# Final normalisation of the first groups moved behind the last expert tile, with the result read-back reordered on the sync queue

A Trainium2 kernel in raw Bass, reviewed for correctness before it was run.

## The reference

~~~python
import numpy as np
import jax
import jax.numpy as jnp
def _softmax(x, axis=-1):
    return jax.nn.softmax(x, axis=axis)
def _gelu(x):
    return jax.nn.gelu(x, approximate=True)
def _silu(x):
    return jax.nn.silu(x)
def _sigmoid(x):
    return jax.nn.sigmoid(x)
def _layernorm(x, axis=-1, eps=1e-05):
    m = jnp.mean(x, axis=axis, keepdims=True)
    v = jnp.var(x, axis=axis, keepdims=True)
    return (x - m) / jnp.sqrt(v + eps)
def _scatter_add(tgt, idx, src, axis=0):
    return tgt.at[idx].add(src)
def _segment_sum(src, seg, n):
    return jax.ops.segment_sum(src, seg, n)
kernel_name = 'mk_decoder_postln_d1_seqx_r8_62f7e4'
def setup_inputs(seed: int=0):
    np.random.seed(seed)
    _w = jnp.asarray
    def _rec_inputs():
        import jax
        import jax.numpy as jnp
        _rk = jax.random.key(seed)
        x = -0.0005847 + 1 * jax.random.normal(jax.random.fold_in(_rk, 1), (32, 128, 128), jnp.float32)
        _lenS = 128 - jax.random.randint(jax.random.fold_in(_rk, 7), (32,), 0, max(1, 128 // 4) + 1, jnp.int32)
        _lenS2 = 128 - jax.random.randint(jax.random.fold_in(_rk, 8), (32,), 0, max(1, 128 // 4) + 1, jnp.int32)
        _ctx_1024P = jax.random.normal(jax.random.fold_in(_rk, 11), (32, 16, 128), jnp.float32)
        _ctx_1024c = jax.random.dirichlet(jax.random.fold_in(_rk, 511), 0.3 * jnp.ones((16,), jnp.float32), (32, 128))
        _ctx_1024t = jnp.einsum('bsk,bkd->bsd', _ctx_1024c, _ctx_1024P)
        _ctx_1024t = _ctx_1024t * jax.lax.rsqrt(jnp.mean(jnp.square(_ctx_1024t)) + 1e-12) * 0.953939
        ctx_1024 = 2.81802e-05 + 1.00001 * (_ctx_1024t + 0.3 * jax.random.normal(jax.random.fold_in(_rk, 611), (32, 128, 128), jnp.float32))
        _validS = jnp.arange(128)[None, :] < _lenS[:, None]
        _validS2 = jnp.arange(128)[None, :] < _lenS2[:, None]
        _causal = jnp.tril(jnp.ones((128, 128), dtype=bool))
        mask_BxS2_ik1 = jnp.where(jnp.broadcast_to(_validS2[:, :], (32, 128)), 1, 0).astype(jnp.int32)
        return (x, ctx_1024, mask_BxS2_ik1)
    x, ctx_1024, mask_BxS2_ik1 = _rec_inputs()
    def _L0_attn_setup():
        import jax, jax.numpy as jnp
        import numpy as np
        B, N, D = (4, 256, 128)
        H, HD = (8, 64)
        FF = 512
        ETA = 0.1
        DT = 0.01
        GAMMA_FLOOR = 0.1
        EPS = 1e-05
        def layernorm(x, g, b):
            m = jnp.mean(x, -1, keepdims=True)
            v = jnp.var(x, -1, keepdims=True)
            return (x - m) * jax.lax.rsqrt(v + EPS) * g + b
        def _cf_scan(d):
            dT = jnp.swapaxes(d, 0, 1)
            def step(c, di):
                a = di - 1.0 / c
                return (a, a)
            _, rest = jax.lax.scan(step, dT[0], dT[1:])
            return jnp.swapaxes(jnp.concatenate([dT[:1], rest], 0), 0, 1)
        def bk_core_diag(V, gamma):
            d = jax.lax.complex(V + 2.0, -gamma)
            a = _cf_scan(d)
            b = _cf_scan(d[:, ::-1])[:, ::-1]
            G = 1.0 / (a + b - d)
            return jnp.stack([G.real, G.imag], axis=-1)
        def hebbian_scan(q, k, v, gamma):
            qT = jnp.transpose(q, (1, 0, 2, 3))
            kT = jnp.transpose(k, (1, 0, 2, 3))
            vT = jnp.transpose(v, (1, 0, 2, 3))
            gT = jnp.swapaxes(gamma, 0, 1)
            W0 = jnp.zeros((q.shape[0], H, HD, HD), dtype=q.dtype)
            def step(W, inp):
                q_t, k_t, v_t, g_t = inp
                decay = jnp.exp(-g_t * DT)[:, None, None, None]
                W = decay * W + ETA * (k_t[..., :, None] * v_t[..., None, :])
                o = jnp.einsum('bhd,bhde->bhe', q_t, W)
                return (W, o)
            _, outs = jax.lax.scan(step, W0, (qT, kT, vT, gT))
            return jnp.transpose(outs, (1, 0, 2, 3)).reshape(q.shape[0], q.shape[1], H * HD)
        key = jax.random.key(seed)
        ks = jax.random.split(key, 12)
        s = lambda fan: 1.0 / np.sqrt(fan)
        return {'x': jax.random.normal(ks[0], (B, N, D), jnp.float32), 'ln1_g': jnp.ones((D,), jnp.float32), 'ln1_b': jnp.zeros((D,), jnp.float32), 'ln2_g': jnp.ones((D,), jnp.float32), 'ln2_b': jnp.zeros((D,), jnp.float32), 'ln3_g': jnp.ones((D,), jnp.float32), 'ln3_b': jnp.zeros((D,), jnp.float32), 'w_pot': jax.random.normal(ks[1], (D, 2), jnp.float32) * s(D), 'b_pot': jnp.zeros((2,), jnp.float32), 'w_bk': jax.random.normal(ks[2], (2, D), jnp.float32) * s(2), 'b_bk': jnp.zeros((D,), jnp.float32), 'w_qkv': jax.random.normal(ks[3], (D, 3 * H * HD), jnp.float32) * s(D), 'b_qkv': jnp.zeros((3 * H * HD,), jnp.float32), 'w_out': jax.random.normal(ks[4], (H * HD, D), jnp.float32) * s(H * HD), 'b_out': jnp.zeros((D,), jnp.float32), 'w_ff1': jax.random.normal(ks[5], (D, FF), jnp.float32) * s(D), 'b_ff1': jnp.zeros((FF,), jnp.float32), 'w_ff2': jax.random.normal(ks[6], (FF, D), jnp.float32) * s(FF), 'b_ff2': jnp.zeros((D,), jnp.float32)}
    _L0_attn_all = _L0_attn_setup()
    _L0_attn_in = {k: v for k, v in _L0_attn_all.items() if k in ('ln1_g', 'ln1_b', 'ln2_g', 'ln2_b', 'ln3_g', 'ln3_b', 'w_pot', 'b_pot', 'w_bk', 'b_bk', 'w_qkv', 'b_qkv', 'w_out', 'b_out', 'w_ff1', 'b_ff1', 'w_ff2', 'b_ff2')}
    del _L0_attn_all
    def _L0_xattn_setup():
        import jax, jax.numpy as jnp
        import numpy as np
        DIM = 128
        NUM_HEADS = 16
        HEAD_DIM = DIM // NUM_HEADS
        SCALE = HEAD_DIM ** (-0.5)
        def _split_heads(x):
            B, L, _ = x.shape
            return x.reshape(B, L, NUM_HEADS, HEAD_DIM).transpose(0, 2, 1, 3)
        key = jax.random.key(seed)
        ks = jax.random.split(key, 12)
        B, Q, S = (4, 900, 512)
        inp = {'query_vectors': jax.random.normal(ks[0], (B, Q, DIM), jnp.float32), 'key_input_flatten': jax.random.normal(ks[1], (B, S, DIM), jnp.float32), 'value_input_flatten': jax.random.normal(ks[2], (B, S, DIM), jnp.float32), 'attention_mask': jax.random.randint(ks[3], (B, S), 0, 2, jnp.int32), 'Wq': jax.random.normal(ks[4], (DIM, DIM), jnp.float32) * 0.02, 'bq': jnp.zeros((DIM,), jnp.float32), 'Wk': jax.random.normal(ks[5], (DIM, DIM), jnp.float32) * 0.02, 'bk': jnp.zeros((DIM,), jnp.float32), 'Wv': jax.random.normal(ks[6], (DIM, DIM), jnp.float32) * 0.02, 'bv': jnp.zeros((DIM,), jnp.float32), 'Wo': jax.random.normal(ks[7], (DIM, DIM), jnp.float32) * 0.02, 'bo': jnp.zeros((DIM,), jnp.float32)}
        return inp
    _L0_xattn_all = _L0_xattn_setup()
    _L0_xattn_in = {k: v for k, v in _L0_xattn_all.items() if k in ('Wq', 'bq', 'Wk', 'bk', 'Wv', 'bv', 'Wo', 'bo')}
    del _L0_xattn_all
    def _L0_ffn_setup():
        import jax, jax.numpy as jnp
        import numpy as np
        B, S, H, M, E, K = (4, 256, 128, 512, 8, 2)
        key = jax.random.key(seed)
        ks = jax.random.split(key, 6)
        x = jax.random.normal(ks[0], (B, S, H), dtype=jnp.float32)
        Wr = jax.random.normal(ks[1], (E, H), dtype=jnp.float32) * (1.0 / np.sqrt(H))
        W1 = jax.random.normal(ks[2], (E, M, H), dtype=jnp.float32) * np.sqrt(2.0 / (H + M))
        b1 = jax.random.normal(ks[3], (E, M), dtype=jnp.float32) * 1e-06
        W2 = jax.random.normal(ks[4], (E, H, M), dtype=jnp.float32) * np.sqrt(2.0 / (H + M))
        b2 = jax.random.normal(ks[5], (E, H), dtype=jnp.float32) * 1e-06
        return {'x': x, 'Wr': Wr, 'W1': W1, 'b1': b1, 'W2': W2, 'b2': b2}
    _L0_ffn_all = _L0_ffn_setup()
    _L0_ffn_in = {k: v for k, v in _L0_ffn_all.items() if k in ('Wr', 'W1', 'b1', 'W2', 'b2')}
    del _L0_ffn_all
    return {'x': x, 'ctx_1024': ctx_1024, 'mask_BxS2_ik1': mask_BxS2_ik1, 'L0_attn_ln1_g': _L0_attn_in['ln1_g'], 'L0_attn_ln1_b': _L0_attn_in['ln1_b'], 'L0_attn_ln2_g': _L0_attn_in['ln2_g'], 'L0_attn_ln2_b': _L0_attn_in['ln2_b'], 'L0_attn_ln3_g': _L0_attn_in['ln3_g'], 'L0_attn_ln3_b': _L0_attn_in['ln3_b'], 'L0_attn_w_pot': _L0_attn_in['w_pot'], 'L0_attn_b_pot': _L0_attn_in['b_pot'], 'L0_attn_w_bk': _L0_attn_in['w_bk'], 'L0_attn_b_bk': _L0_attn_in['b_bk'], 'L0_attn_w_qkv': _L0_attn_in['w_qkv'], 'L0_attn_b_qkv': _L0_attn_in['b_qkv'], 'L0_attn_w_out': _L0_attn_in['w_out'], 'L0_attn_b_out': _L0_attn_in['b_out'], 'L0_attn_w_ff1': _L0_attn_in['w_ff1'], 'L0_attn_b_ff1': _L0_attn_in['b_ff1'], 'L0_attn_w_ff2': _L0_attn_in['w_ff2'], 'L0_attn_b_ff2': _L0_attn_in['b_ff2'], 'L0_xattn_Wq': _L0_xattn_in['Wq'], 'L0_xattn_bq': _L0_xattn_in['bq'], 'L0_xattn_Wk': _L0_xattn_in['Wk'], 'L0_xattn_bk': _L0_xattn_in['bk'], 'L0_xattn_Wv': _L0_xattn_in['Wv'], 'L0_xattn_bv': _L0_xattn_in['bv'], 'L0_xattn_Wo': _L0_xattn_in['Wo'], 'L0_xattn_bo': _L0_xattn_in['bo'], 'L0_ffn_Wr': _L0_ffn_in['Wr'], 'L0_ffn_W1': _L0_ffn_in['W1'], 'L0_ffn_b1': _L0_ffn_in['b1'], 'L0_ffn_W2': _L0_ffn_in['W2'], 'L0_ffn_b2': _L0_ffn_in['b2']}
def reference(x, ctx_1024, mask_BxS2_ik1, L0_attn_ln1_g, L0_attn_ln1_b, L0_attn_ln2_g, L0_attn_ln2_b, L0_attn_ln3_g, L0_attn_ln3_b, L0_attn_w_pot, L0_attn_b_pot, L0_attn_w_bk, L0_attn_b_bk, L0_attn_w_qkv, L0_attn_b_qkv, L0_attn_w_out, L0_attn_b_out, L0_attn_w_ff1, L0_attn_b_ff1, L0_attn_w_ff2, L0_attn_b_ff2, L0_xattn_Wq, L0_xattn_bq, L0_xattn_Wk, L0_xattn_bk, L0_xattn_Wv, L0_xattn_bv, L0_xattn_Wo, L0_xattn_bo, L0_ffn_Wr, L0_ffn_W1, L0_ffn_b1, L0_ffn_W2, L0_ffn_b2):
    import jax
    import jax.numpy as jnp
    def _L0_attn_ref(x, ln1_g, ln1_b, ln2_g, ln2_b, ln3_g, ln3_b, w_pot, b_pot, w_bk, b_bk, w_qkv, b_qkv, w_out, b_out, w_ff1, b_ff1, w_ff2, b_ff2):
        import jax, jax.numpy as jnp
        import numpy as np
        B, N, D = (4, 256, 128)
        H, HD = (8, 64)
        FF = 512
        ETA = 0.1
        DT = 0.01
        GAMMA_FLOOR = 0.1
        EPS = 1e-05
        def layernorm(x, g, b):
            m = jnp.mean(x, -1, keepdims=True)
            v = jnp.var(x, -1, keepdims=True)
            return (x - m) * jax.lax.rsqrt(v + EPS) * g + b
        def _cf_scan(d):
            dT = jnp.swapaxes(d, 0, 1)
            def step(c, di):
                a = di - 1.0 / c
                return (a, a)
            _, rest = jax.lax.scan(step, dT[0], dT[1:])
            return jnp.swapaxes(jnp.concatenate([dT[:1], rest], 0), 0, 1)
        def bk_core_diag(V, gamma):
            d = jax.lax.complex(V + 2.0, -gamma)
            a = _cf_scan(d)
            b = _cf_scan(d[:, ::-1])[:, ::-1]
            G = 1.0 / (a + b - d)
            return jnp.stack([G.real, G.imag], axis=-1)
        def hebbian_scan(q, k, v, gamma):
            qT = jnp.transpose(q, (1, 0, 2, 3))
            kT = jnp.transpose(k, (1, 0, 2, 3))
            vT = jnp.transpose(v, (1, 0, 2, 3))
            gT = jnp.swapaxes(gamma, 0, 1)
            W0 = jnp.zeros((q.shape[0], H, HD, HD), dtype=q.dtype)
            def step(W, inp):
                q_t, k_t, v_t, g_t = inp
                decay = jnp.exp(-g_t * DT)[:, None, None, None]
                W = decay * W + ETA * (k_t[..., :, None] * v_t[..., None, :])
                o = jnp.einsum('bhd,bhde->bhe', q_t, W)
                return (W, o)
            _, outs = jax.lax.scan(step, W0, (qT, kT, vT, gT))
            return jnp.transpose(outs, (1, 0, 2, 3)).reshape(q.shape[0], q.shape[1], H * HD)
        b, n, d = x.shape
        xn1 = layernorm(x, ln1_g, ln1_b)
        pot = xn1 @ w_pot + b_pot
        V = pot[..., 0]
        gamma = jax.nn.softplus(pot[..., 1]) + GAMMA_FLOOR
        bk_features = bk_core_diag(V, gamma)
        x = x + bk_features @ w_bk + b_bk
        xn2 = layernorm(x, ln2_g, ln2_b)
        qkv = (xn2 @ w_qkv + b_qkv).reshape(b, n, 3, H, HD)
        q, k, v = (qkv[:, :, 0], qkv[:, :, 1], qkv[:, :, 2])
        heb = hebbian_scan(q, k, v, gamma)
        x = x + heb @ w_out + b_out
        xn3 = layernorm(x, ln3_g, ln3_b)
        x = x + jax.nn.gelu(xn3 @ w_ff1 + b_ff1) @ w_ff2 + b_ff2
        return x
    def _L0_xattn_ref(query_vectors, key_input_flatten, value_input_flatten, attention_mask, Wq, bq, Wk, bk, Wv, bv, Wo, bo):
        import jax, jax.numpy as jnp
        import numpy as np
        DIM = 128
        NUM_HEADS = 16
        HEAD_DIM = DIM // NUM_HEADS
        SCALE = HEAD_DIM ** (-0.5)
        def _split_heads(x):
            B, L, _ = x.shape
            return x.reshape(B, L, NUM_HEADS, HEAD_DIM).transpose(0, 2, 1, 3)
        B, Q, D = query_vectors.shape
        q = _split_heads(query_vectors @ Wq.T + bq) * SCALE
        k = _split_heads(key_input_flatten @ Wk.T + bk)
        v = _split_heads(value_input_flatten @ Wv.T + bv)
        scores = jnp.einsum('bhqd,bhsd->bhqs', q, k)
        scores = scores + attention_mask.astype(scores.dtype)[:, None, None, :] * -100.0
        probs = jax.nn.softmax(scores, axis=-1)
        ctx = jnp.einsum('bhqs,bhsd->bhqd', probs, v)
        ctx = ctx.transpose(0, 2, 1, 3).reshape(B, Q, D)
        return ctx @ Wo.T + bo
    def _L0_ffn_ref(x, Wr, W1, b1, W2, b2):
        import jax, jax.numpy as jnp
        import numpy as np
        B, S, H, M, E, K = (4, 256, 128, 512, 8, 2)
        logits = jnp.einsum('bsh,eh->bse', x, Wr)
        probs = jax.nn.softmax(logits, axis=-1)
        top_v, top_i = jax.lax.top_k(probs, K)
        top_v = top_v / jnp.sum(top_v, axis=-1, keepdims=True)
        out = jnp.zeros_like(x)
        for e in range(E):
            w_e = jnp.sum(jnp.where(top_i == e, top_v, 0.0), axis=-1)
            h = jnp.einsum('bsh,mh->bsm', x, W1[e]) + b1[e]
            h = jax.nn.gelu(h, approximate=False)
            y = jnp.einsum('bsm,hm->bsh', h, W2[e]) + b2[e]
            out = out + y * w_e[..., None]
        return out
    x = _layernorm(x + _L0_attn_ref(x, L0_attn_ln1_g, L0_attn_ln1_b, L0_attn_ln2_g, L0_attn_ln2_b, L0_attn_ln3_g, L0_attn_ln3_b, L0_attn_w_pot, L0_attn_b_pot, L0_attn_w_bk, L0_attn_b_bk, L0_attn_w_qkv, L0_attn_b_qkv, L0_attn_w_out, L0_attn_b_out, L0_attn_w_ff1, L0_attn_b_ff1, L0_attn_w_ff2, L0_attn_b_ff2), axis=-1)
    x = _layernorm(x + _L0_xattn_ref(x, ctx_1024, ctx_1024, mask_BxS2_ik1, L0_xattn_Wq, L0_xattn_bq, L0_xattn_Wk, L0_xattn_bk, L0_xattn_Wv, L0_xattn_bv, L0_xattn_Wo, L0_xattn_bo), axis=-1)
    x = _layernorm(x + _L0_ffn_ref(x, L0_ffn_Wr, L0_ffn_W1, L0_ffn_b1, L0_ffn_W2, L0_ffn_b2), axis=-1)
    return x
_drawn_inputs = setup_inputs
def setup_inputs(seed=0):
    import zlib
    import numpy as np
    out = dict(_drawn_inputs(seed))
    spreads = {'L0_attn_ln1_g': (1.0, 0.2),
     'L0_attn_ln1_b': (0.0, 0.1),
     'L0_attn_ln2_g': (1.0, 0.2),
     'L0_attn_ln2_b': (0.0, 0.1),
     'L0_attn_ln3_g': (1.0, 0.2),
     'L0_attn_ln3_b': (0.0, 0.268),
     'L0_attn_b_pot': (0.0, 0.1),
     'L0_attn_b_bk': (0.0, 0.1),
     'L0_attn_b_qkv': (0.0, 0.1),
     'L0_attn_b_out': (0.0, 0.1),
     'L0_attn_b_ff1': (0.0, 0.27),
     'L0_attn_b_ff2': (0.0, 0.1),
     'L0_xattn_bq': (0.0, 0.8),
     'L0_xattn_bk': (0.0, 2.0),
     'L0_xattn_bv': (0.0, 0.1),
     'L0_xattn_bo': (0.0, 0.1)}
    factors = {'L0_xattn_Wq': 7.667, 'L0_xattn_Wk': 7.659, 'L0_ffn_b1': 64.0, 'L0_ffn_b2': 64.0}
    for name, (base, spread) in spreads.items():
        noise = np.random.default_rng([zlib.crc32(name.encode()), seed]).standard_normal(out[name].shape)
        drawn = base * np.exp(spread * noise) if base else spread * noise
        out[name] = jnp.asarray(drawn.astype(out[name].dtype))
    for name, factor in factors.items():
        out[name] = (out[name] * factor).astype(out[name].dtype)
    return out
~~~

## The kernel before

This version passed the check below.

Parts that the change does not touch are left out, as marked.

~~~python
from contextlib import ExitStack
import math
import numpy as np
import concourse.bass as bass
from concourse import mybir
F32 = mybir.dt.float32
BF16 = mybir.dt.bfloat16
U32 = mybir.dt.uint32
F32R = mybir.dt.float32r
I32 = mybir.dt.int32
ALU = mybir.AluOpType
ACT = mybir.ActivationFunctionType
AX = mybir.AxisListType
P = 128
SEQS = 32
T = 4
G = SEQS // T
GT = T * P
HEADS, HD = 8, 64
PAIRS = HEADS // 2
XH, XD = 16, 8
XC = XH // 4
FF = 512
FC = FF // P
EXP = 8
TOPK = 2
AG = 6
TILES = SEQS * TOPK + EXP - 1
TA = AG * T * TOPK - EXP + 1
TB = TILES - TA
EARLY = AG * T * TOPK + EXP - 1
REGION = (SEQS + EXP) * P
SEGS = 2 * EXP
YBUFS = 8
ROWS = 15
W1B = 8
BACK_AT = 66
EARLY_NORMS, NORMS_AT = 3, 60
HX = 6
RW = P + 4
HOME, GATE = P, P + 1
PADS = 2 * EXP - 1
ETA, DT, GAMMA_FLOOR, EPS = 0.1, 0.01, 0.1, 1e-5
XSCALE = XD ** -0.5
MASKED = -100.0
CL = 8
CN = P // CL
FAR = 1.0e5
AHEAD = (["decay", "xh2T"] + [f"{n}{p}" for p in range(PAIRS) for n in ("q", "k")]
         + [f"v{t}" for t in range(T)]
         + ["at0r0", "at0r1", "at1r0", "at1r1", "hpv0", "at2r0", "at2r1", "hpv1", "wo0",
            "at3r0", "at3r1", "hpv2", "wo1", "hpv3", "wo2", "wo3", "kf", "cv", "xh3T"])
def four(name):
    return [f"{name}i{i}" for i in range(4)]
def pair(name):
    return [f"{name}r{r}" for r in range(2)]
JOBS = (
    "ff1c0 ff1c1 ff1c2 ff1c3 ks0 ks1 ks2 ks3 xh2T ff2t0 ff2t1 ff2t2 ff2t3 decay k0 q0 xaT q1 qf k1 q2 "
    "qs0 qs1 qs2 qs3 k2 mx0i0 mx0i1 mx0i2 mx0i3 q3 v0 k3 mT0 mx1i0 mx1i1 mx1i2 mx1i3 v1 st0i0 st0i1 "
    "st0i2 st0i3 v2 mT1 mx2i0 mx2i1 mx2i2 mx2i3 xpv0 st1i0 st1i1 st1i2 st1i3 ctT0 v3 mT2 mx3i0 mx3i1 "
    "mx3i2 mx3i3 xpv1 st2i0 st2i1 st2i2 st2i3 ctT1 at0r0 at0r1 mT3 xpv2 st3i0 st3i1 st3i2 st3i3 at1r0 "
    "at1r1 ctT2 hpv0 xpv3 at2r0 at2r1 ctT3 wo0 hpv1 cxT at3r0 at3r1 xo0 xo1 xo2 xo3 wo1 hpv2 hpv3 wo2 "
    "xbT wo3 rl kf cv xh3T rank "
).split()
NB = 8
BANK = dict(zip(JOBS, map(int, ("76145237646505246103134502746105437261075432145671430567346021753416752013456214"
                            "17254206176306451035274"))))
NTH = {name: sum(BANK[m] == BANK[name] for m in JOBS[:n]) for n, name in enumerate(JOBS)}
PER_GROUP = [sum(1 for b in BANK.values() if b == n) for n in range(NB)]
BANK_FIRST = {name: n % NB for n, name in enumerate(AHEAD)}
BANK_FIRST.update((name, BANK[name]) for name in ("kf", "cv", "xh3T"))
NTH_FIRST = {name: sum(BANK_FIRST[m] == BANK_FIRST[name] for m in AHEAD[:n]) for n, name in enumerate(AHEAD)}
FIRST = [sum(BANK_FIRST[m] == n for m in AHEAD) for n in range(NB)]
LAST_JOBS = (
    "ff1c0 ff1c1 ff1c2 ff1c3 ks0 ks1 ks2 ks3 ff2t0 ff2t1 ff2t2 ff2t3 xaT qf qs0 qs1 qs2 qs3 "
    "mx0i0 mx0i1 mx0i2 mx0i3 mT0 mx1i0 mx1i1 mx1i2 mx1i3 mT1 mx2i0 mx2i1 mx2i2 mx2i3 mT2 "
    "mx3i0 mx3i1 mx3i2 mx3i3 mT3 st0i0 st0i1 st0i2 st0i3 st1i0 st1i1 st1i2 st1i3 xpv0 "
    "st2i0 st2i1 st2i2 st2i3 ctT0 xpv1 st3i0 st3i1 st3i2 st3i3 ctT1 xpv2 xpv3 ctT2 ctT3 "
    "cxT xo0 xo1 xo2 xo3 xbT rl rank "
).split()
BANK_LAST = {name: (7, 2, 5, 4)[n % 4] for n, name in enumerate(LAST_JOBS)}
LAST = [sum(b == n for b in BANK_LAST.values()) for n in range(NB)]
NTH_LAST = {name: sum(BANK_LAST[m] == BANK_LAST[name] for m in LAST_JOBS[:n]) for n, name in enumerate(LAST_JOBS)}
ROW_BANK, HIDDEN_BANKS = 1, (0, 6)
ONE_OUT, OUT_BANKS = 31, (3, 4)
def out_bank(j):
    return OUT_BANKS[j % 2 if j >= ONE_OUT else 0]
def is_last(g):
    return isinstance(g, int) and g == G - 1
def bank_of(g, name):
    return (BANK_FIRST if g is None else BANK_LAST if is_last(g) else BANK)[name]
def bass_decoder(nc, A):
    ctx = ExitStack()
    with ctx:
        def sb(name, shape, dt=F32):
            return ctx.enter_context(nc.sbuf_tensor(name, shape, dt))
        def sem(name):
            return ctx.enter_context(nc.semaphore(name))
        bank = [ctx.enter_context(nc.psum_tensor(f"bank{n}", [P, 512], F32)) for n in range(NB)]
        x_all = sb("x_all", [P, SEQS + 2 * T, P])
        ident = sb("ident", [P, P])
        antid = sb("antid", [P, P])
        tri = sb("tri", [P, P])
        after = sb("after", [P, P])
        ident_b = sb("ident_b", [P, P], BF16)
        future_b = sb("future_b", [P, P], BF16)
        ones = sb("ones", [P, P])
        pos_only = sb("pos_only", [P, P])
        pos_only_b = sb("pos_only_b", [P, P], BF16)
        mask_i = sb("mask_i", [P, GT], I32)
        mask_b = sb("mask_b", [P, GT], BF16)
        ln1_g, ln1_b = sb("ln1_g", [P, 1]), sb("ln1_b", [P, 1])
        ln2_g, ln2_b = sb("ln2_g", [P, 1]), sb("ln2_b", [P, 1])
        ln3_g, ln3_b = sb("ln3_g", [P, 1]), sb("ln3_b", [P, 1])
        w_pot, b_pot = sb("w_pot", [P, 2]), sb("b_pot", [1, 2])
        w_potg, w_potc = sb("w_potg", [P, 2]), sb("w_potc", [P, 2])
        pot_bias = sb("pot_bias", [P, 2])
        mean_w = sb("mean_w", [P, P])
        lnb_cols = sb("lnb_cols", [P, 3, P])
        w_bk_bc = sb("w_bk_bc", [P, 2, P])
        b_bk_bc = sb("b_bk_bc", [P, P])
        w_qkv = sb("w_qkv", [P, 3 * HEADS * HD])
        b_qk = sb("b_qk", [P, 2 * PAIRS])
        bg_qk = sb("bg_qk", [P, 2 * PAIRS])
        bg_v = sb("bg_v", [P, FF])
        w_out = sb("w_out", [P, PAIRS, P])
        b_out_bc = sb("b_out_bc", [P, P])
        w_ff1 = sb("w_ff1", [P, FF])
        b_ff1, bg_ff1 = sb("b_ff1", [P, FC]), sb("bg_ff1", [P, FC])
        w_ff2 = sb("w_ff2", [P, FC, P])
        b_ff2_bc = sb("b_ff2_bc", [P, P])
        wq_t, wk_t = sb("wq_t", [P, P]), sb("wk_t", [P, P])
        bq_col, bk_col = sb("bq_col", [P, 1]), sb("bk_col", [P, 1])
        q_ones, k_ones = sb("q_ones", [P, XC]), sb("k_ones", [P, XC])
        place_r = sb("place_r", [P, 4, P], F32R)
        wv_t, wo_t = sb("wv_t", [P, P]), sb("wo_t", [P, P])
        bv_col, bo_row = sb("bv_col", [P, 1]), sb("bo_row", [1, P])
        bo_bc = sb("bo_bc", [P, P])
        wr_t = sb("wr_t", [P, EXP])
        w1c = [sb(f"w1c{n}", [P, FF + FC]) for n in range(W1B)]
        b2_bc = sb("b2_bc", [P, EXP, P])
        iota_e = sb("iota_e", [P, EXP])
        iota_t = sb("iota_t", [1, TA])
        counts = sb("counts", [P, EXP])
        slot_base = sb("slot_base", [P, EXP])
        full_base = sb("full_base", [P, EXP])
        tri_b = sb("tri_b", [P, P], BF16)
        ones_b = sb("ones_b", [P, P], BF16)
        xb_rows = [sb(f"xb_rows{k}", [P, T, RW]) for k in range(TOPK)]
        home_all = sb("home_all", [P, SEQS, TOPK], U32)
        n_rows_i = sb("n_rows_i", [1, EXP], I32)
        n_tiles_i = sb("n_tiles_i", [1, EXP], I32)
        n_full = sb("n_full", [1, EXP])
        n_tiles = [sb(f"n_tiles{n}", [1, EXP]) for n in range(2)]
        runs = [sb(f"runs{n}", [1, 2 * SEGS + 1]) for n in range(2)]
        taken = sb("taken", [1, EXP + 1])
        ends_i = sb("ends_i", [1, EXP], I32)
        firsts = sb("firsts", [1, SEGS])
        seg_base = sb("seg_base", [1, SEGS])
        offsets = sb("offsets", [1, 1 + SEGS])
        steps = sb("steps", [1, SEGS])
        begun_sb = sb("begun", [1, SEGS * TB])
        tab_f = sb("tab_f", [1, 2, TA])
        wrap = sb("wrap", [1, TB])
        tab = [sb(f"tab{n}", [1, 2, m], I32) for n, m in enumerate((TA, TB))]
        euler = sb("euler", [P, T])
        minus_half = sb("minus_half", [P, SEQS])
        act_warm = sb("act_warm", [P, 1])
        gamma = sb("gamma", [P, SEQS + T])
        green = sb("green", [P, 2, SEQS + 2 * T])
        vpad = sb("vpad", [P, T, XH, 32])
        negmax = [sb(f"negmax{n}", [P, 4, 32]) for n in range(2)]
        xbk = sb("xbk", [P, T, P])
        cumg = sb("cumg", [P, T, P])
        group_ctx, ctx = ctx, ctx.enter_context(ExitStack())
        xT_all = sb("xT_all", [P, SEQS * P])
        future = sb("future", [P, P])
        st1 = sb("st1", [P, SEQS, 6])
        mv1 = sb("mv1", [P, SEQS, 2])
        rstd1 = sb("rstd1", [P, SEQS])
        zpot = sb("zpot", [P, 2, SEQS])
        zabs, zln = sb("zabs", [P, SEQS]), sb("zln", [P, SEQS])
        diag = sb("diag", [P, 2, SEQS])
        d_row = sb("d_row", [2 * SEQS, 2, P])
        di_sign = sb("di_sign", [2 * SEQS, 2, P])
        Y = sb("Y", [2 * SEQS, CL + 2, 2, 2, CN])
        Ya = sb("Ya", [2 * SEQS, 2, 2, CN])
        Yb = sb("Yb", [2 * SEQS, 2, 2, CN])
        Yc = sb("Yc", [2 * SEQS, 2, 2, CN])
        C = sb("C", [2 * SEQS, CN, 2, 2, 4])
        Cs = sb("Cs", [2 * SEQS, CN, 16])
        cmax, crec = sb("cmax", [2 * SEQS, CN]), sb("crec", [2 * SEQS, CN])
        S = sb("S", [2 * SEQS, CN + 1, 4])
# ... lines 194 to 196 left out
        Z = sb("Z", [2 * SEQS, CL + 1, 4, CN])
# ... lines 198 to 312 left out
        scattered, xb_free = sem("scattered"), sem("xb_free")
        table_link, table_ready = sem("table_link"), sem("table_ready")
        padded, ends_ready = sem("padded"), sem("ends_ready")
        x_in = [sem(f"x_in{n}") for n in range(ROWS)]
        y_out = [sem(f"y_out{n}") for n in range(YBUFS)]
        turned, fed = sem("turned"), sem("fed")
        h_mm, gelu_done, y_mm, y_added = (
            sem("h_mm"), sem("gelu_done"), sem("y_mm"), sem("y_added"))
        combined = sem("combined")
        y_back = [sem(f"y_back{n}") for n in range(T)]
        shiftc_ready, rest_out = sem("shiftc_ready"), sem("rest_out")
        bnc_ready, mvc_ready, varc_ready, rstdc_ready, outc_ready = (
            sem("bnc_ready"), sem("mvc_ready"), sem("varc_ready"),
            sem("rstdc_ready"), sem("outc_ready"))
        stored = sem("stored")
        dve_held, pool_held, sp_held = sem("dve_held"), sem("pool_held"), sem("sp_held")
        y_drained = sem("y_drained")
        LN3, LN2, LNA, LNB = range(4)
        xs = nc.dram_tensor("expert_in", (EXP * REGION + GT * TOPK, RW), F32, kind="Internal").ap()
        ys = nc.dram_tensor("expert_out", (SEQS * P * TOPK + PADS * P, P), F32, kind="Internal").ap()
        def nth(g, name):
            b = bank_of(g, name)
            if g is None:
                return NTH_FIRST[name]
            return g * PER_GROUP[b] + (FIRST[b] + (NTH_LAST if is_last(g) else NTH)[name])
        def take(pe, g, name):
            b = bank_of(g, name)
            pe.wait_ge(free[b], nth(g, name) + 1)
            return bank[b]
        def filled(eng, g, name):
            b = bank_of(g, name)
            eng.wait_ge(full[b], nth(g, name) + 1)
            return bank[b]
        def drained(eng, g, name):
            eng.wait_ge(free[bank_of(g, name)], nth(g, name) + 2)
        def settled(eng, g, name):
            b = BANK[name]
            assert PER_GROUP[b] - NTH[name] == FIRST[b] - NTH_FIRST[name]
            eng.wait_ge(free[b], g * PER_GROUP[b] + (NTH_FIRST[name] + 2))
        def pad(eng):
            for e in range(EXP):
                n_pad = 1 if e < EXP - 1 else EXP
                end = eng.value_load(ends_i[0:1, e:e + 1], min_val=e * REGION, max_val=e * REGION + SEQS * P)
                rows = xs[bass.ds(end, n_pad * P), :]
                eng.dma_start(rows.bitcast(U32), A["spare"][e * P:(e + n_pad) * P, :]).then_inc(padded, 16)
        def batch_of(j):
            return (0, j) if j < TA else (1, j - TA)
        def ln_nth(k, t):
            return k * T + t
        block = ctx.enter_context(nc.Block())
        POT_LOADS = [
            (w_pot[:, :], A["w_pot"]), (ln1_g[:, :], A["ln1_g"]), (ln1_b[:, :], A["ln1_b"]),
            (b_pot[:, :], A["b_pot"]),
        ]
        PRE_LOADS = [
            (ident[:, :], A["ident"]), (antid[:, :], A["antid"]), (fold_id[:, :], A["fold_id"]),
            (b_bk_bc[:, :], A["b_bk"].broadcast_to([P, P])), (tri[:, :], A["tri"]),
        ]
        LOADS = [
            (after[:, :], A["after"]), (future[:, :], A["future"]),
            (pos_only[:, :], A["pos_only"]),
            (ln2_g[:, :], A["ln2_g"]), (ln2_b[:, :], A["ln2_b"]),
            (ln3_g[:, :], A["ln3_g"]), (ln3_b[:, :], A["ln3_b"]),
            (w_bk_bc[:, 0, :], A["w_bk"][0:1, :].broadcast_to([P, P])),
            (w_bk_bc[:, 1, :], A["w_bk"][1:2, :].broadcast_to([P, P])),
            (w_qkv[:, :], A["w_qkv"]), (b_qk[:, :], A["b_qk"]), (b_v_row[:, :], A["b_v"]),
            (w_out[:, :, :], A["w_out"]), (b_out_bc[:, :], A["b_out"].broadcast_to([P, P])),
            (w_ff1[:, :], A["w_ff1"]), (b_ff1[:, :], A["b_ff1"]), (w_ff2[:, :, :], A["w_ff2"]),
            (b_ff2_bc[:, :], A["b_ff2"].broadcast_to([P, P])),
            (wq_t[:, :], A["wq_t"]), (wk_t[:, :], A["wk_t"]),
            (bq_col[:, :], A["bq"]), (bk_col[:, :], A["bk"]),
            (q_ones[:, :], A["q_ones"]), (k_ones[:, :], A["k_ones"]),
            (place[:, :, :], A["place"]),
            (wv_t[:, :], A["wv_t"]), (wo_t[:, :], A["wo_t"]), (bv_col[:, :], A["bv"]),
            (bo_row[:, :], A["bo"]), (wr_t[:, :], A["wr_t"]),
            (iota_e[:, :], A["iota_e"].broadcast_to([P, EXP])), (iota_t[:, :], A["iota_t"]),
            (home_all[:, :, :], A["home"]),
            (slot_u[:, :, :], A["no_slot"]),
            (slot_base[:, :], A["slot_base"].broadcast_to([P, EXP])),
            (full_base[:, :], A["full_base"].broadcast_to([P, EXP])),
            (seg_base[:, :], A["seg_base"]),
        ]
        EXPERT_LOADS = [
            (b2_bc[:, :, :], A["b2"].unsqueeze(0).broadcast_to([P, EXP, P])),
        ]
        @block.sync
        def _(sp):
            for q in range(4):
                part = slice(q * 2 * GT, (q + 1) * 2 * GT)
                sp.dma_start(x_all[:, 8 * q:8 * q + 8, :],
                             A["x"][:, 8 * q:8 * q + 8, :]).then_inc(x_loaded[q], 16)
                sp.dma_start(xT_all[:, part], A["xT"][:, part]).then_inc(xT_loaded[q], 16)
            for dst, src in PRE_LOADS:
                sp.dma_start(dst, src).then_inc(pre_loaded, 16)
            for dst, src in LOADS:
                sp.dma_start(dst, src).then_inc(weights_loaded, 16)
            def load_mask(at):
                sp.dma_start(mask_i[0:P:32, :], A["mask"][:, bass.ds(at, GT)].broadcast_to([4, GT])
                             ).then_inc(mask_loaded, 16)
            sp.wait_ge(green_ready, 1)
            def load_context(at):
                sp.dma_start(ctxT[:, :], A["ctxT"][:, bass.ds(at, GT)]).then_inc(ctx_loaded, 16)
                load_mask(at)
            load_context(0)
            with sp.Fori(0, AG) as g:
                filled(sp, g, f"ks{XC - 1}")
                load_context(g * GT + GT)
                sp.wait_ge(scattered, g * (16 * T * TOPK) + 16 * T * TOPK)
                sp.sem_inc(xb_free, 1)
            filled(sp, AG, f"ks{XC - 1}")
            load_context(AG * GT + GT)
            sp.wait_ge(scattered, 16 * (AG + 1) * T * TOPK)
            sp.sem_inc(xb_free, 1)
            sp.wait_ge(xf_ready, G)
            sp.wait_ge(xbk_ready, G)
            sp.dma_start(w2_t, A["w2_t"]).then_inc(w2_loaded, 16)
            sp.wait_ge(table_ready, 1)
            def weights_in(j):
                n, nth_tile = batch_of(j)
                e = sp.value_load(tab[n][0:1, 0, nth_tile:nth_tile + 1], min_val=0, max_val=EXP - 1)
                if j >= W1B:
                    sp.wait_ge(gelu_done, j - W1B + 1)
                    sp.sem_inc(sp_held, 1)
                sp.dma_start(w1c[j % W1B][:, :], A["w1_t"][:, bass.ds(e, 1), :].rearrange("p a n -> p (a n)")
                             ).then_inc(x_in[j % ROWS], 16)
            def row_in(j):
                n, nth_tile = batch_of(j)
                row = sp.value_load(tab[n][0:1, 1, nth_tile:nth_tile + 1], min_val=0, max_val=EXP * REGION - P)
                if j >= ROWS:
                    sp.wait_ge(y_out[(j - ROWS) % YBUFS], 16 * ((j - ROWS) // YBUFS + 1))
                    sp.sem_inc(sp_held, 1)
                sp.dma_start(rows_sb[:, j % ROWS, :], xs[bass.ds(row, P), :]).then_inc(x_in[j % ROWS], 16)
            filled(sp, AG, "hpv3")
            for j in range(TA):
                row_in(j)
                weights_in(j)
            sp.wait_ge(ends_ready, 1)
            pad(sp)
            sp.wait_ge(table_ready, 2)
            sp.wait_ge(padded, 16 * EXP)
            sp.wait_ge(scattered, 16 * (SEQS + T) * TOPK)
            both = ys[0:SEQS * P * TOPK, :].rearrange("(p s k) n -> p s (k n)", p=P, k=TOPK)
            def rows_back(g, first=0, last=T):
                if g >= T:
                    sp.wait_ge(combined, g - T + 1)
                    sp.sem_inc(sp_held, 1)
                sp.dma_start(two_rows[g][:, first:last, :, :].rearrange("p t k n -> p t (k n)"),
                             both[:, g * T + first:g * T + last, :]).then_inc(y_back[g % T], 16)
            for j in range(TA, BACK_AT):
                row_in(j)
                weights_in(j)
            for n in range(YBUFS):
                sp.wait_ge(y_out[n], 16 * len(range(n, EARLY, YBUFS)))
            filled(sp, G - 1, "xpv3")
            for j in range(BACK_AT, TILES):
                if j - BACK_AT < AG:
                    rows_back(j - BACK_AT)
                row_in(j)
                weights_in(j)
            for g in range(TILES - BACK_AT, AG):
                rows_back(g)
            def result_out(g):
                sp.wait_ge(outc_ready, g + 1)
                sp.sem_inc(sp_held, 1)
                sp.dma_start(A["out"][:, g * T:g * T + T, :], acc[g][:, :, :]).then_inc(stored, 16)
            for g in range(EARLY_NORMS):
                result_out(g)
            for n in range(YBUFS):
                sp.wait_ge(y_out[n], 16 * len(range(n, TILES, YBUFS)))
            for g in range(AG, G):
                rows_back(g)
            for g in range(EARLY_NORMS, G):
                if g + 1 == G:
                    sp.wait_ge(rest_out, 1)
                result_out(g)
            sp.wait_ge(stored, 16 * G)
        @block.scalar
        def _(act):
            for dst, src in POT_LOADS:
                act.dma_start(dst, src).then_inc(pot_loaded, 16)
            act.wait_ge(z_ready, 1)
            nc.scalar.activation(zabs[:, :], zpot[:, 1, :], ACT.Abs).then_inc(abs_done, 1)
            act.wait_ge(abs_done, 1)
            nc.scalar.activation(zln[:, :], zabs[:, :], ACT.Exp, scale=-1.0).then_inc(exp_done, 1)
            act.wait_ge(exp_done, 1)
            nc.scalar.activation(zabs[:, :], zln[:, :], ACT.Ln, bias=1.0).then_inc(zln_ready, 1)
            act.wait_ge(weights_loaded, 16 * len(LOADS))
            act.wait_ge(ones_ready, 2)
            nc.scalar.activation(lnb_cols[:, 1, :], ones[:, :], ACT.Copy, scale=ln2_b[:, 0:1]).then_inc(cols_ready, 1)
            nc.scalar.activation(lnb_cols[:, 2, :], ones[:, :], ACT.Copy, scale=bv_col[:, 0:1]).then_inc(cols_ready, 1)
            for dst, src in EXPERT_LOADS:
                act.dma_start(dst, src).then_inc(experts_loaded, 16)
            nc.scalar.activation(w_out[:, :, :], w_out[:, :, :], ACT.Copy, scale=ETA).then_inc(folded, 1)
            nc.scalar.activation(wq_t[:, :], wq_t[:, :], ACT.Copy, scale=XSCALE).then_inc(folded, 1)
            nc.scalar.activation(place_r[:, :, :], place[:, :, :], ACT.Copy).then_inc(folded, 1)
            nc.scalar.activation(ident_b[:, :], ident[:, :], ACT.Copy).then_inc(folded, 1)
            nc.scalar.activation(future_b[:, :], future[:, :], ACT.Copy).then_inc(folded, 1)
            nc.scalar.activation(pos_only_b[:, :], pos_only[:, :], ACT.Copy).then_inc(folded, 1)
            nc.scalar.activation(tri_b[:, :], tri[:, :], ACT.Copy).then_inc(folded, 1)
            act.wait_ge(bias_mm, 3)
            nc.scalar.activation(w_qkv[:, :], w_qkv[:, :], ACT.Copy, scale=ln2_g[:, 0:1]).then_inc(folded, 1)
            nc.scalar.activation(w_ff1[:, :], w_ff1[:, :], ACT.Copy, scale=ln3_g[:, 0:1]).then_inc(folded, 1)
            act.wait_ge(bias_ready, 4)
            act.wait_ge(folded, 12)
            def drain(g, name, dst, func=ACT.Copy, bias=None, scale=1.0, src=None):
                b = filled(act, g, name)
                src_ap = b[:, :] if src is None else src(b)
                kw = {} if bias is None else {"bias": bias}
                nc.scalar.activation(dst, src_ap, func, scale=scale, **kw).then_inc(free[bank_of(g, name)], 1)
            def queries(g, p):
                drain(g, f"q{p}", qT[:, p, :], ACT.Identity, bias=bg_qk[:, p:p + 1])
            def high_part(g, name, bias):
                b = filled(act, g, name)
                nc.scalar.activation(high[:, :], b[:, :], ACT.Identity, bias=bias).then_inc(high_ready, 1)
            def keys_high(g):
                high_part(g, "kf", bk_col[:, 0:1])
            def queries_high(g):
                high_part(g, "qf", bq_col[:, 0:1])
            def keys(g, p):
                drain(g, f"k{p}", kT[:, p, :], ACT.Identity, bias=bg_qk[:, PAIRS + p:PAIRS + p + 1])
            def heb_copy(g, t):
                drain(g, f"hpv{t}", hebT[t % 2][:, :, :].rearrange("p a n -> p (a n)"))
            def placed_keys(g, c):
                b = filled(act, g, f"ks{c}")
                nc.scalar.activation(kr[:, c, :], b[:, :], ACT.Identity, bias=k_ones[:, c:c + 1]
                                     ).then_inc(free[bank_of(g, f"ks{c}")], 1)
            def placed_queries(g, c):
                b = filled(act, g, f"qs{c}")
                nc.scalar.activation(qr[:, c, :], b[:, :], ACT.Identity, bias=q_ones[:, c:c + 1]
                                     ).then_inc(free[bank_of(g, f"qs{c}")], 1)
            def context_values(g):
                drain(g, "cv", vpad[:, :, :, 0:XD].rearrange("p t h d -> p (t h) d"),
                      src=lambda b: b[:, :].rearrange("p (n d) -> p n d", d=XD))
            act.wait_ge(green_ready, 1)
            drain(None, "decay", decay[:, :, :].rearrange("p t n -> p (t n)"), ACT.Exp, scale=-DT)
            drain(None, "xh2T", xqT[:, :])
            for p in range(PAIRS):
                queries(None, p)
            for t in range(T):
                heb_copy(None, t)
            nc.scalar.activation(act_warm[:, :], minus_half[:, 0:1], ACT.Gelu_apprx_tanh)
            keys_high(None)
            context_values(None)
            drain(None, "xh3T", xnT[:, :])
            def exps(g, t):
                for i in range(4):
                    drain(g, f"st{t}i{i}", pT[t % 2][:, i, :, :].rearrange("p c n -> p (c n)"), ACT.Exp)
            def attended(g, t):
                drain(g, f"xpv{t}", cT[t % 2][:, :, :].rearrange("p c n -> p (c n)"))
            def first_layer(g):
                for c in range(FC):
                    drain(g, f"ff1c{c}", hT[:, c, :], ACT.Gelu_apprx_tanh, bias=bg_ff1[:, c:c + 1])
            def second_rows(g):
                act.wait_ge(xn_ready[LNB], ln_nth(g, T - 1) + 1)
                nc.scalar.activation(xb_rows[1][:, :, 0:P], xb[:, :, :], ACT.Copy).then_inc(xb_copied, 1)
            def ratios(g):
                act.wait_ge(below_ready, g + 1)
                nc.scalar.activation(ratio[:, :], below[:, :], ACT.Exp).then_inc(ratio_ready, 1)
            def group(g):
                first_layer(g)
                drain(g, "xh2T", xqT[:, :])
                for c in range(XC):
                    placed_keys(g, c)
                drain(g, "decay", decay[:, :, :].rearrange("p t n -> p (t n)"), ACT.Exp, scale=-DT)
                queries(g, 0)
                drain(g, "xaT", xnT[:, :])
                keys(g, 0)
                queries(g, 1)
                queries_high(g)
                keys(g, 1)
                queries(g, 2)
                placed_queries(g, 0)
                placed_queries(g, 2)
                queries(g, 3)
                keys(g, 3)
                exps(g, 0)
                attended(g, 0)
                exps(g, 1)
                attended(g, 1)
                exps(g, 2)
                attended(g, 2)
                exps(g, 3)
                heb_copy(g, 0)
                attended(g, 3)
                drain(g, "cxT", cxT[:, :])
                heb_copy(g, 1)
                heb_copy(g, 2)
                heb_copy(g, 3)
                drain(g, "xbT", xnT[:, :])
                nc.scalar.activation(act_warm[:, :], minus_half[:, 0:1], ACT.Gelu_apprx_tanh)
                second_rows(g)
                ratios(g)
                drain(g, "xh3T", xnT[:, :])
                keys_high(g)
                context_values(g)
            with act.Fori(0, G - 1) as g:
                group(g)
            def gelu(j):
                act.wait_ge(h_mm, j + 1)
                if j >= HX:
                    act.wait_ge(y_mm, j - HX + 1)
                for c in range(FC):
                    ins = nc.scalar.activation(hx[j % HX][:, c, :], bank[HIDDEN_BANKS[j % 2]][:, c * P:(c + 1) * P],
                                               ACT.Gelu, bias=w1c[j % W1B][:, FF + c:FF + c + 1])
                ins.then_inc(gelu_done, 1)
            def gelu_table():
                nc.scalar.activation(act_warm[:, :], minus_half[:, 0:1], ACT.Gelu)
            def exp_table():
                nc.scalar.activation(act_warm[:, :], minus_half[:, 0:1], ACT.Exp)
            g = G - 1
            first_layer(g)
            gelu(0)
            for c in range(XC):
                placed_keys(g, c)
            for j in range(1, 4):
# ... lines 628 to 650 left out
            second_rows(g)
            for j in range(27, NORMS_AT + 5):
                gelu(j)
            def last_norm(g):
# ... lines 655 to 658 left out
                ins.then_inc(outc_ready, 1)
            for j in range(NORMS_AT + 5, TILES):
                gelu(j)
                if (j - NORMS_AT - 5) % 2 == 0 and (j - NORMS_AT - 5) // 2 < EARLY_NORMS:
                    last_norm((j - NORMS_AT - 5) // 2)
            for g in range(EARLY_NORMS, G):
                last_norm(g)
        @block.gpsimd
        def _(pool):
# ... lines 668 to 769 left out
            def group(g):
                if g is not AG:
                    first_sum_in(g + 2)
                row_out(0, 0)
# ... lines 774 to 778 left out
                row_out(1, 0)
                if g is not AG:
                    ln_scale(LN2, g + 2, 0, T)
                row_out(1, 1)
# ... lines 783 to 803 left out
                rows_chosen(g)
            with pool.Fori(0, AG) as g:
                group(g)
            group(AG)
            def second_ratio(g):
                pool.wait_ge(below_ready, g + 1)
# ... lines 810 to 840 left out
            def last_scale(g):
# ... lines 842 to 846 left out
                nc.gpsimd.tensor_tensor(rstdc[g][:, :], varec[g][:, :], minus_half[:, 0:T], ALU.pow
                                        ).then_inc(rstdc_ready, 1)
            for j in range(26, TILES):
                results_out(j)
                if (j - NORMS_AT) % 2 == 0 and 0 <= (j - NORMS_AT) // 2 < EARLY_NORMS:
                    last_scale((j - NORMS_AT) // 2)
            for g in range(EARLY_NORMS, G):
                last_scale(g)
        @block.vector
        def _(dve):
# ... lines 857 to 1194 left out
            ZERO = SEGS
# ... lines 1196 to 1249 left out
            def group(g):
                if g is AG:
                    first_counts()
                dve.wait_ge(xsum_ready, g + 1)
                for t in range(T):
                    after_ff(g, t)
                for t in range(T):
                    ln_apply(LNA, g, t, x2[:, t, :], xa[:, t, :])
                if g is AG:
                    queries_low(g)
                else:
# ... lines 1261 to 1264 left out
                keys(g, 2)
                if g is AG:
                    first_starts()
                maxima(g, 0)
# ... lines 1269 to 1280 left out
                shifted(g, 3)
                if g is AG:
                    first_table()
                decayed(g, 0)
# ... lines 1285 to 1310 left out
                nc.vector.tensor_copy(slot_u[:, :, :], slot_f[:, :, :]).then_inc(slot_ready, 1)
                if g is not AG:
                    drained(dve, g, "xh2T")
                    first_norm(g + 2)
            with dve.Fori(0, AG) as g:
                group(g)
            group(AG)
            def expert_of(j):
                n, nth_tile = batch_of(j)
# ... lines 1320 to 1338 left out
            def results_of(j):
                if j > 0:
                    weighed(j - 1)
                results(j)
                if j + 4 < TILES:
                    if j + 4 == TA:
                        dve.wait_ge(table_ready, 2)
                    experts.append(expert_of(j + 4))
            g = G - 1
            filled(dve, AG, "hpv3")
            dve.wait_ge(table_ready, 1)
            dve.wait_ge(experts_loaded, 16 * len(EXPERT_LOADS))
# ... lines 1351 to 1428 left out
            def shift(g):
                dve.wait_ge(rstdc_ready, g + 1)
                nc.vector.scalar_tensor_tensor(out=shiftc[g][:, :], in0=mvc[g][:, :, 0], scalar=-1.0,
                                               in1=rstdc[g][:, :], op0=ALU.mult, op1=ALU.mult
                                               ).then_inc(shiftc_ready, 1)
            for j in range(32, TILES):
                if j % 2 == 0 and j // 2 + 2 <= (TILES - 1) // 2:
                    pair_in(j // 2 + 2)
                if (j - NORMS_AT - 3) % 2 == 0 and 0 <= (j - NORMS_AT - 3) // 2 < EARLY_NORMS:
                    shift((j - NORMS_AT - 3) // 2)
                results_of(j)
                if (j - NORMS_AT) % 2 == 0 and 0 <= (j - NORMS_AT) // 2 < EARLY_NORMS:
                    halves_added((j - NORMS_AT) // 2)
                    moments((j - NORMS_AT) // 2)
            weighed(TILES - 1)
            for g in range(EARLY_NORMS, G):
                halves_added(g)
                moments(g)
                if g > EARLY_NORMS:
                    shift(g - 1)
            shift(G - 1)
# ... lines 1450 to 1455 left out
        def _(pe):
# ... lines 1457 to 1796 left out
            def turn_pair(p):
                for j in range(2 * p, min(2 * p + 2, TILES)):
                    pe.wait_ge(x_in[j % ROWS], 32 * (j // ROWS + 1))
                    ins = nc.tensor.transpose(bank[ROW_BANK][:, j % 2 * P:(j % 2 + 1) * P], xt[j % ROWS], ident[:, :])
                ins.then_inc(turned, 1)
            def hidden(j):
# ... lines 1803 to 1808 left out
                ins.then_inc(h_mm, 1)
                if j % 2 == 0 and j + 2 < TILES:
                    turn_pair(j // 2 + 1)
            def outputs(j):
# ... lines 1813 to 1894 left out
            outputs(28)
            for j in range(29, TILES):
                if j + 1 < TILES:
                    hidden(j + 1)
                if j == TA:
                    pe.wait_ge(table_ready, 2)
                outputs(j)
def host_layout(inp):
# ... lines 1903 to 1918 left out
    return {
# ... lines 1920 to 1930 left out
        "fold_id": c(np.tile(np.eye(SEQS, dtype=np.float32), (2, 1))),
# ... lines 1932 to 1957 left out
        "seg_base": np.tile(np.arange(EXP, dtype=np.float32) * REGION, 2).reshape(1, SEGS),
    }
def kernel(**inputs):
# ... lines 1961 to 1964 left out
    A = {k[3:]: nc.dram_tensor(k, v.shape, mybir.dt.from_np(v.dtype), kind="ExternalInput").ap()
         for k, v in arrays.items()}
    A["out"] = nc.dram_tensor("out", (P, SEQS, P), F32, kind="ExternalOutput").ap()
# ... lines 1968 to 1971 left out
~~~

## The change

The tail of the kernel combines the two expert rows of each token, normalises them and stores the result, group by group. This version runs that tail for all eight groups after the last expert tile, by setting `EARLY_NORMS` to 0, so that the tile pipeline on the engines is no longer interrupted. The sync engine still fetches the first four groups during the last tiles, since they take no `combined` wait. Groups 4 and 5 are fetched once every tile's rows and weights have been issued.

~~~diff
--- before.py
+++ after.py
@@ -34,9 +34,9 @@
 YBUFS = 8
 ROWS = 15
 W1B = 8
 BACK_AT = 66
-EARLY_NORMS, NORMS_AT = 3, 60
+EARLY_NORMS, NORMS_AT = 0, 60
 HX = 6
 RW = P + 4
 HOME, GATE = P, P + 1
 PADS = 2 * EXP - 1
@@ -464,13 +464,13 @@
             for n in range(YBUFS):
                 sp.wait_ge(y_out[n], 16 * len(range(n, EARLY, YBUFS)))
             filled(sp, G - 1, "xpv3")
             for j in range(BACK_AT, TILES):
-                if j - BACK_AT < AG:
+                if j - BACK_AT < T:
                     rows_back(j - BACK_AT)
                 row_in(j)
                 weights_in(j)
-            for g in range(TILES - BACK_AT, AG):
+            for g in range(T, AG):
                 rows_back(g)
             def result_out(g):
                 sp.wait_ge(outc_ready, g + 1)
                 sp.sem_inc(sp_held, 1)
~~~

## The check

The check is the build for the chip, then a run in the instruction-level simulator with its race detector on. The run must end, and the outputs must be finite and agree with the reference within bounds. The ways it can end:

A. it passes
B. a data race: two accesses to the same memory (SBUF, PSUM or DRAM) that nothing orders, a PSUM bank conflict among them
C. a semaphore race: a wait that different increments can meet, or an increment or clear that is not ordered with a wait and can change what the wait sees
D. deadlock or hang: instructions wait on each other for ever, whether the build finds the cycle, the simulator stops, or the run times out
E. NaN or inf turns up in an output or on the way
F. wrong values: finite, but they differ from the reference by more than the check allows
G. a read of memory that was never written or still holds another tile's data, or an access out of bounds
H. the build refuses the kernel: no space, an operand or instruction that the hardware rules do not allow, or a check of the builder such as low-precision accumulation
I. the chip stops the program with an error

## The review, before the run

The constants are G=8, T=4, AG=6, TA=41, TILES=71, BACK_AT=66 and EARLY=55.

**Deadlock on the sync queue (highest risk).** `rows_back(g)` for g >= 4 waits `combined >= g - T + 1`. `combined` now advances only in the vector engine's tail, after `weighed(70)`.
- With the old bound `j - BACK_AT < AG`, `rows_back(4)` would run at j=70 ahead of `row_in(70)`. It would wait for `halves_added(0)`, which would wait for tile 70, and that is a cycle.
- The new bound `< T` issues groups 0 to 3 at j=66..69, and these take no `combined` wait. At j=70 only the row and the weights are issued.
- `range(T, AG)` then issues groups 4 and 5, needing `combined` 1 and 2. The `y_out` waits follow, then groups 6 and 7, needing 3 and 4. Each of the eight groups is fetched exactly once.
- `row_in(70)` waits `y_out[7] >= 112`, which is tile 55. `weights_in(70)` waits `gelu_done >= 63`. Neither depends on the tail.

**Cycle among the tail engines.** The vector engine runs `halves_added(g)`, `moments(g)` and `shift(g-1)` in order.
- `halves_added(0..3)` needs only fetches already issued. `halves_added(4)` needs `rows_back(4)`, which needs `halves_added(0)`.
- `shift(0)` needs `rstdc_ready >= 1` from the Pool engine's `last_scale(0)`, which follows `results_out(70)` and needs no output of the sync queue's tail.
- `result_out(0)` now sits behind `rows_back(7)`, which needs only `combined >= 4`. The visible code waits on `stored` only at the end. No cycle is found.

**Counts.** All early branches become empty because `0 <= k < 0` never holds. On the scalar engine the argument at j >= 65 is non-negative, and `< 0` fails.
- `last_scale`, `halves_added`, `moments` and `last_norm` each run over `range(0, 8)`.
- `shift` runs for 0..6 through `g > EARLY_NORMS`, and then `shift(G - 1)`, giving eight.
- `outc_ready` reaches 8 and `stored` reaches 128. `rest_out` is still awaited before the last store.

**`y_back`.** Groups g and g+4 share one semaphore. The second DMA starts only after `combined >= g + 1`, which `halves_added(g)` reaches after using the first. The two sets of 16 increments are therefore ordered.

**`two_rows` reuse.** If groups g and g+4 shared a buffer, the same `combined` wait would order the overwrite after the read. Groups 3 and 7 already ran this way in the passing version, entirely in the tail.

**Data kept longer in `two_rows[0..2]`.** The fetches start no earlier than before. A tile buffer overlapping them would likely already have raced with these DMAs at j=66..68. `two_rows[3]` already waited past tile 70.

**Lost ordering (least trusted place).** Formerly `last_norm(2)` preceded `gelu(70)` on the scalar queue, so groups 0 to 2 finished their norms before group 3 began. That edge is gone.
- It matters only if `acc[g]`, `mvc[g]`, `varec[g]`, `rstdc[g]` or `shiftc[g]` share storage between groups. Their declarations are not shown.
- A ring of period 1 to 4 would already have been exercised among groups 3 to 7. Only a period of 5 to 7 would be newly exposed, and indexing by `g` suggests eight separate buffers.
- `acc[0..2]` were being stored with no visible wait before the later groups wrote, which also suggests separate storage.

**DRAM.** `rows_back(0..5)` still follows the `y_out` waits for the first 55 tiles. Groups 6 and 7 still follow the waits for all 71. Moving groups 4 and 5 later cannot expose unwritten rows.

**Build, PSUM and numerics.** No shape, operand, dtype, allocation or PSUM bank changes. The arithmetic and its order within each group are identical, so values should not move.

Chances: A 93%, B 2%, C 1%, D 2.5%, E 0.3%, F 0.5%, G 0.3%, H 0.3%, I 0.1%.

Forecast: A

## The result

The version passed the check. It also gave the right result on a Trainium2 chip.

## An earlier try

An earlier version of this change deadlocked:

~~~text
DeadlockException: Deadlock detected!
simulate(): machine quiescent with 7 timeline(s) still parked — deadlock:
  core 0 I-12226: parked on DeviceAcquire { device: Engine { engine: PE, component: WAIT_STAGE }, role: OTHER, parts: DeviceParts { mask: 65535, mode: 0 } }
  core 0 I-12226: parked on SemWait { wait: SyncWait { sync_type: semaphore, id: 216, ant_name: Some("x_in10"), wait_mode: sem_ge_imm, wait_value: Some(160), wait_reg: None }, receive_overhead_ns: 29 }
  core 0 I-12228: parked on DeviceAcquire { device: Engine { engine: PE, component: WAIT_STAGE }, role: OTHER, parts: DeviceParts { mask: 65535, mode: 0 } }
  core 0 I-2465: parked on SemWait { wait: SyncWait { sync_type: semaphore, id: 235, ant_name: Some("combined"), wait_mode: sem_ge_imm, wait_value: Some(1), wait_reg: None }, receive_overhead_ns: 0 }
  core 0 I-3284: parked on SemWait { wait: SyncWait { sync_type: semaphore, id: 231, ant_name: Some("h_mm"), wait_mode: sem_ge_imm, wait_value: Some(70), wait_reg: None }, receive_overhead_ns: 4 }
[cut]
~~~

From that version to this one:

~~~diff
--- before.py
+++ after.py
@@ -459,23 +459,23 @@
                 sp.dma_start(two_rows[g][:, first:last, :, :].rearrange("p t k n -> p t (k n)"),
                              both[:, g * T + first:g * T + last, :]).then_inc(y_back[g % T], 16)
             for j in range(TA, BACK_AT):
                 row_in(j)
                 weights_in(j)
             for n in range(YBUFS):
                 sp.wait_ge(y_out[n], 16 * len(range(n, EARLY, YBUFS)))
             filled(sp, G - 1, "xpv3")
             for j in range(BACK_AT, TILES):
-                if j - BACK_AT < AG:
+                if j - BACK_AT < T:
                     rows_back(j - BACK_AT)
                 row_in(j)
                 weights_in(j)
-            for g in range(TILES - BACK_AT, AG):
+            for g in range(T, AG):
                 rows_back(g)
             def result_out(g):
                 sp.wait_ge(outc_ready, g + 1)
                 sp.sem_inc(sp_held, 1)
                 sp.dma_start(A["out"][:, g * T:g * T + T, :], acc[g][:, :, :]).then_inc(stored, 16)
             for g in range(EARLY_NORMS):
                 result_out(g)
             for n in range(YBUFS):
                 sp.wait_ge(y_out[n], 16 * len(range(n, TILES, YBUFS)))
~~~

## Which parts matter

Each of these was run through the same check:

- the change without its part at lines 38 to 38 (from `EARLY_NORMS, NORMS_AT = 3, 60`) of the kernel before: passed the check
- the change without its part at lines 468 to 468 (from `if j - BACK_AT < AG:`) of the kernel before: deadlocked ("DeadlockException: Deadlock detected! / simulate(): machine quiescent with 7 timeline(s) still parked — deadlock: /   core 0 I-12229: parked on DeviceAcquire { device: Engine { engine: PE, component: WAIT_STAGE }, role: OTHER, parts: DeviceParts { mask: 65535, mode: 0 } }")
- the change without its part at lines 472 to 472 (from `for g in range(TILES - BACK_AT, AG):`) of the kernel before: deadlocked ("DeadlockException: Deadlock detected! / simulate(): machine quiescent with 18 timeline(s) still parked — deadlock: /   core 0 I-12400: parked on SemWait { wait: SyncWait { sync_type: semaphore, id: 97, ant_name: Some("barrier_Pool_Activation_PE_DVE_SP_release"), wait_mode: sem_ge_imm, wait_value: Some(1), wait_reg: None }, receive_overhead_ns: 12 }")

## Why

The risk is a cycle through the sync queue, and the earlier try shows it. That version differs from this one only in the two read-back bounds, so it already had `EARLY_NORMS` at 0.

**How the earlier try locked.** The sync loop runs `rows_back(j - BACK_AT)` before `row_in(j)`. With the old bound AG=6, the trip j=70 ran `rows_back(4)`, whose `sp.wait_ge(combined, g - T + 1)` is a wait for 1. The tool lists that wait on `combined` with value 1. `row_in(70)` and `weights_in(70)` follow it in code order. They raise `x_in[70 % 15]`, which is `x_in10`.

On the tensor engine, `hidden(68)` calls `turn_pair(35)`, which covers only tile 70. It waits `32 * (70 // 15 + 1)` = 160 on `x_in10`, as the tool prints. `hidden(69)` comes after it, so `gelu(69)` stays at `h_mm` 70, as printed too.

On the vector engine, `halves_added(0)` comes after `weighed(TILES - 1)`. The line that raises `combined` is left out. The name and this cycle place it there. So sync waits for the vector tail, which waits for tile 70, whose loads sit behind the sync wait.

**Why the version before did not lock.** With `EARLY_NORMS` at 3, `halves_added(0)` ran in the vector loop at j=60, so `combined` could reach 1 before tile 70. The same bound was safe only because of that.

**Why this version holds.** With `< T`, trips 66 to 69 issue groups 0 to 3, which skip the `combined` wait because of `if g >= T:`. Trip 70 issues only its row and weights. `row_in(70)` waits for `y_out[7]` at 112, which is tile 55, and `weights_in(70)` waits for `gelu_done` 63. Neither depends on the tail. Groups 4 to 7 then need `combined` 1 to 4, and `halves_added(0)` to `halves_added(3)`, whose bodies are left out, combine groups whose fetches are already issued.

**The runs with a part left out.**
- Keeping `EARLY_NORMS` at 3 with the new bounds passes, so the new read-back order also passes the check on its own.
- Keeping `if j - BACK_AT < AG:` deadlocks, by the cycle above.
- Keeping `range(TILES - BACK_AT, AG)` deadlocks. That range is 5 to 5, so group 4 is never fetched. `y_back[0]` then gets 16 rather than 32, and the use of group 4 presumably waits for ever. The wait itself is in left-out lines, and the one printed line is a wait on a barrier across the engines, so the exact park is inferred.

The two bounds are therefore a pair: the first moves group 4 out of the loop, and the second picks it up.

**Counts.** With 0 early norms every in-loop branch tested against `EARLY_NORMS` is empty. The tails run 0 to 7. `shift` runs 0 to 6 under `g > EARLY_NORMS`, then `shift(G - 1)`. So `outc_ready` reaches 8 and `stored` reaches 128.

**Not settled.** Whether `acc`, `mvc` or `rstdc` share storage between groups is not visible. The race detector was quiet on this run. Nothing shown gives the time gained or lost.

## On a chip

The version gave the right result on a Trainium2 chip. The Trainium skill's page "DMA: Bandwidth & Descriptors" says that two transfers in flight on one semaphore can satisfy a wait early, and groups g and g+4 share `y_back[g % T]`. The code holds the second back with the `combined` wait, and a single good run shows no more than that one timing.

## The review in hindsight

The forecast was right. The deciding step was that the old bound "would wait for `halves_added(0)`, which would wait for tile 70, and that is a cycle", followed by the check that trip 70 now issues only its row and weights. The earlier try confirms that cycle down to the semaphore values. The count "Each of the eight groups is fetched exactly once" also proved essential, because the run with the old second range skipped group 4 and deadlocked. The concern about shared per-group storage was stated as resting on unseen declarations, and the race detector reported nothing there.

## What to carry to other kernels

When work is moved from inside a pipelined loop to its tail, look on every in-order queue for waits on the semaphore that the work raises, and check what is queued behind those waits. If such a wait stands ahead of a load that is needed before the increment it waits for, the two form a cycle. Here one constant turned a safe prefetch bound into a deadlock without that line changing. When a range is split between a loop and a remainder, change both bounds together and count that each index occurs exactly once.
